# A change to a kernel

A Trainium2 kernel in Tile for eight cores. Each change is traced through the code before it is run; then its result is given, and at the end why.

## The inputs

From the reference program:

~~~python
kernel_name = 'mk_adj_preln_d1_adj_r2_1bcdfb'
_drawn_inputs = setup_float32
def setup_float32(seed: int=0):
    np.random.seed(seed)
    _w = jnp.asarray
    def _rec_inputs():
        import jax
        import jax.numpy as jnp
        _gk = jax.random.key(0)
        x = 7.22e-05 + 1 * jax.random.normal(jax.random.fold_in(_gk, 1), (64, 128, 1024), jnp.float32)
        _a = jax.random.bernoulli(jax.random.fold_in(_gk, 2), 0.015625, (128, 128))
        _a = jnp.logical_or(_a, jnp.swapaxes(_a, -1, -2))
        _a = jnp.logical_or(_a, jnp.eye(128, dtype=bool))
        _af = _a.astype(jnp.float32)
        _af = _af * jax.random.uniform(jax.random.fold_in(_gk, 3), (128, 128), jnp.float32, 0.05, 0.27663)
        adj = _af
        return (x, adj)
    x, adj = _rec_inputs()
    def _L0_gnn_setup():
        import jax, jax.numpy as jnp
        import numpy as np
        N, B, T = (1024, 16, 128)
        key = jax.random.key(0)
        k1, k2, k3, k4 = jax.random.split(key, 4)
        x = jax.random.normal(k1, (B, T, N), dtype=jnp.float32)
        weight = jax.random.normal(k2, (T, T), dtype=jnp.float32) * (1.0 / np.sqrt(T))
        bias = jax.random.normal(k3, (T,), dtype=jnp.float32) * 0.01
        u = jax.random.uniform(k4, (N * N, 2), dtype=jnp.float32, minval=1e-06, maxval=1.0 - 1e-06)
        gumbel = -jnp.log(-jnp.log(u))
        return {'x': x, 'weight': weight, 'bias': bias, 'gumbel': gumbel}
    _L0_gnn_all = _L0_gnn_setup()
    _L0_gnn_in = {k: v for k, v in _L0_gnn_all.items() if k in ('bias', 'gumbel')}
    del _L0_gnn_all
    return {'x': x, 'adj': adj, 'L0_gnn_bias': _L0_gnn_in['bias'], 'L0_gnn_gumbel': _L0_gnn_in['gumbel']}
def setup_float32(seed=0):
    import zlib
    import numpy as np
    out = dict(_drawn_inputs(seed))
    spreads = {}
    factors = {'L0_gnn_bias': 6.086, 'L0_gnn_gumbel': 8.0}
    for name, (base, spread) in spreads.items():
        noise = np.random.default_rng([zlib.crc32(name.encode()), seed]).standard_normal(out[name].shape)
        drawn = base * np.exp(spread * noise) if base else spread * noise
        out[name] = jnp.asarray(drawn.astype(out[name].dtype))
    for name, factor in factors.items():
        out[name] = (out[name] * factor).astype(out[name].dtype)
    return out
def setup_inputs():
    return {k: jnp.asarray(v).astype(jnp.bfloat16) for k, v in setup_float32(0).items()}
~~~

## The kernel

This version passes the check below.

~~~python
import numpy as np
from concourse import mybir, bass
from concourse.libnrt import PhysicalAddress, get_dma_mask_from_physical, logical_to_physical_core_id
F32 = mybir.dt.float32
BF = mybir.dt.bfloat16
F16 = mybir.dt.float16
OP = mybir.AluOpType
AF = mybir.ActivationFunctionType
GROUPS = [list(range(8))]
BIG = 3.0e38
MAGIC = 1.5 * 2.0 ** 23
def input_shard_spec():
    return {"x": (("core_a", "core_b", "hbm"), None, None)}
def routes(arm):
    me = arm.logical % 8
    base = arm.logical - me
    phys = [logical_to_physical_core_id(base + r, arm.node_id_4, trn_type="TRN2") for r in range(8)]
    mask = get_dma_mask_from_physical(phys[me], phys[0])
    return me, PhysicalAddress.from_phys(phys[0], node_id=arm.node_id_4), mask
def kernel(tc, ins, outs):
    nc = tc.nc
    x, w, bias, gum = ins["x"], ins["adj"], ins["L0_gnn_bias"], ins["L0_gnn_gumbel"]
    out = outs[0]
    V, S, G, T = nc.vector, nc.scalar, nc.gpsimd, nc.tensor
    eye = np.eye(128, dtype=np.float32)
    idtab = nc.inline_tensor(eye)
    idctab = nc.inline_tensor(eye * np.float32(1.0 / 64e-12))
    negtab = nc.inline_tensor(eye * np.float32(-BIG))
    pid_sp, pid_v = nc.sync.partition_id(), nc.vector.partition_id()
    NP = 4
    NS = 5
    pcs = [slice(256 * p, 256 * p + 256) for p in range(NP)]
    with tc.sbuf_pool(name="sb", bufs=1) as P:
        X = P.tile([128, 8, 1024], BF, name="X")
        RECV = P.tile([128, 7, 8, 1024], BF, name="RECV")
        XW = P.tile([128, 8, 8, 128], BF, name="XW")
        WALL = P.tile([128, 8, 1024], BF, name="WALL")
        XR = P.tile([128, 2, 8, 64], BF, name="XR")
        XNALL = P.tile([128, 8, 128], BF, name="XNALL")
        DGA = P.tile([128, 8, 8], F32, name="DGA")
        NMW = RECV[:, 2, :, 0:512]
        NMALL = NMW.bitcast(F16)
        HX = P.tile([128, 3, 1024], BF, name="HX")
        H = [RECV[:, 6, b, :] for b in range(5)] + [HX[:, b, :] for b in range(3)]
        def scratch(slot, kb, n, dt):
            v = RECV[:, slot - 1, :, :].rearrange("p u n -> p (u n)")[:, 512 * kb:512 * kb + n * (2 if dt is F32 else 1)]
            return v.bitcast(dt) if dt is not BF else v
        early = tc.psum_pool(name="ps", bufs=1)
        PP = early.__enter__()
        n_ps = [0]
        def bank(tag, w=512, bufs=1):
            n_ps[0] += 1
            return PP.tile([128, w], F32, name=f"ps{n_ps[0]}", tag=tag, bufs=bufs)
        def ps():
            return bank("r", 1024, 2)
        Q0, Q1, H1 = slice(0, 256), slice(256, 512), slice(512, 1024)
        chunks = [(q, u) for q in (Q0, Q1, H1) for u in range(8)]
        groups = [((0,), 1, 4), ((0,), 4, 8), ((1,), 1, 4), ((1,), 4, 8)]
        groups += [(g, 1, 8) for g in ((2,), (3,), (4,), (5,), (6, 7), (8, 9), (10, 11, 12), (13, 14, 15), (16,), (17,), (18, 19), (20, 21), (22, 23))]
        groups = [(*g, k) for k, g in enumerate(groups)]
        with tc.manual_schedule(), tc.collective(replica_groups=GROUPS, shared_outs=[t[:] for t in (RECV, WALL, XR, XNALL, DGA)], sems=5 + NS + 4 + len(groups)) as cc:
            s_xr0, s_xr1, s_xn, s_d, s_loc = cc.sems[:5]
            s_n, s_w, s_out = cc.sems[5:5 + NS], cc.sems[5 + NS:9 + NS], cc.sems[9 + NS:]
            wsb = P.tile([128, 128], BF, name="wsb")
            idf = P.tile([128, 128], F32, name="idf")
            bsb = P.tile([128, 1], BF, name="bsb")
            grow = scratch(6, 0, 2048, BF).rearrange("p (j two) -> p j two", two=2)
            gcol = scratch(6, 4, 2048, BF).rearrange("p (c j two) -> p c j two", c=8, two=2)
            g3 = gum[:, :].rearrange("(i j) two -> i j two", j=1024)
            idc = P.tile([128, 128], F32, name="idc")
            negI = P.tile([128, 128], F32, name="negI")
            for h in range(2):
                nc.sync.dma_start(out=X[:, 0, 512 * h:512 * h + 512], in_=x[0, :, 512 * h:512 * h + 512])
            for b in range(1, 8):
                nc.sync.dma_start(out=X[:, b, :], in_=x[b, :, :])
                if b == 1:
                    nc.sync.dma_start(out=idf[:], in_=idtab[:, :])
                    nc.sync.dma_start(out=wsb[:], in_=w[:, :])
            nc.sync.dma_start(out=gcol, in_=g3[:, bass.ds(pid_sp * 128, 128), :].rearrange("(c p) j two -> p c j two", p=128))
            nc.sync.dma_start(out=grow, in_=g3[bass.ds(pid_sp * 128, 128), :, :])
            nc.sync.dma_start(out=idc[:], in_=idctab[:, :])
            nc.sync.dma_start(out=negI[:], in_=negtab[:, :])
            nc.sync.dma_start(out=bsb[:], in_=bias[:].rearrange("(p a) -> p a", a=1))
            onesb = P.tile([128, 128], BF, name="onesb")
            epst = P.tile([128, 1], F32, name="epst")
            EW = P.tile([128, 256], BF, name="EW")
            bsf = P.tile([128, 1], F32, name="bsf")
            idb = EW[:, 0:128]
            mhalf = P.tile([128, 1], F32, name="mhalf")
            m512 = P.tile([128, 1], F32, name="m512")
            quarter = P.tile([128, 128], F16, name="quarter")
            nI16 = P.tile([128, 128], F16, name="nI16")
            warm = P.tile([128, 1], F32, name="warm")
            G.memset(epst[:], 1e-5)
            G.memset(mhalf[:], -0.5)
            G.memset(onesb[:], 1.0)
            S.activation(warm[:], epst[:], AF.Sqrt)
            G.tensor_copy(out=EW[:, 0:128], in_=idf[:])
            G.tensor_copy(out=EW[:, 128:256], in_=wsb[:])
            G.memset(m512[:], -512.0)
            G.memset(quarter[:], 0.25 / 128)
            stat = P.tile([128, 8, 8], F32, name="stat")
            SS = P.tile([128, 8], F32, name="SS")
            RS = P.tile([128, 8], F32, name="RS")
            bst = P.tile([128, 2, 6], F32, name="bst")
            scr = scratch(4, 8, 1024, BF)
            sc2 = scratch(4, 10, 1024, BF)
            EWB = P.tile([128, 8, 256], BF, name="EWB")
            SD = P.tile([128, 3], F32, name="SD")
            xs_ps = [bank(t) for t in ("a0", "a1", "m1", "m2")]
            st = lambda b, k: stat[:, b, k:k + 1]
            def stats(b):
                if b == 7:
                    V.bn_stats(out=bst[:, 0, :], in_=X[:, b, 0:512])
                    V.bn_stats(out=bst[:, 1, :], in_=X[:, b, 512:1024])
                elif b == 0:
                    V.tensor_scalar(scr[:, 0:512], X[:, b, 0:512], 1.0, 0.0, OP.mult, OP.add, accum_out=st(b, 0))
                    V.tensor_scalar(scr[:, 512:1024], X[:, b, 512:1024], 1.0, 0.0, OP.mult, OP.add, accum_out=st(b, 2))
                else:
                    V.tensor_scalar(scr, X[:, b, :], 1.0, 0.0, OP.mult, OP.add, accum_out=st(b, 0))
            def stats2(b):
                if b == 7:
                    V.bn_aggr(out=stat[:, b, 5:7], in_=bst[:])
                    S.activation(SD[:, 2:3], st(b, 6), AF.Sqrt, bias=epst[:], scale=1.0)
                    return
                if b == 0:
                    V.tensor_scalar(st(b, 1), st(b, 0), st(b, 2), -1.0 / 1024, OP.add, OP.mult)
                else:
                    V.tensor_scalar(st(b, 1), st(b, 0), -1.0 / 1024, None, OP.mult)
                S.activation(sc2, X[:, b, :], AF.Square, bias=st(b, 1), scale=1.0, accum_out=SS[:, b:b + 1])
                if b >= 5:
                    S.activation(SD[:, b - 5:b - 4], SS[:, b:b + 1], AF.Sqrt, bias=epst[:], scale=1.0 / 1024)
                elif b in (1, 3, 4):
                    n = 1 if b == 4 else 2
                    r = RS[:, b + 1 - n:b + 1]
                    G.tensor_scalar(r, SS[:, b + 1 - n:b + 1], 1.0 / 1024, 1e-5, OP.mult, OP.add)
                    G.tensor_tensor(r, r, mhalf[:].to_broadcast([128, n]), OP.pow)
                    for k in {1: (0, 1), 3: (2,), 4: (4,)}[b]:
                        G.tensor_scalar(EWB[:, k, 0:128], idb, RS[:, k:k + 1], None, OP.mult)
            def relu(b):
                V.tensor_scalar(H[b], X[:, b, :], st(b, 1), 0.0, OP.add, OP.max)
            def diag(b):
                V.tensor_scalar(EWB[:, b, 0:128], idb, RS[:, b:b + 1], None, OP.mult)
            def norm(b):
                hb = H[b].rearrange("p (k s h f) -> p h k s f", k=2, s=4, h=2)
                for q in range(4):
                    T.matmul(xs_ps[q][:, 0:256], lhsT=EWB[:, b, 0:128], rhs=hb[:, q // 2, q % 2], start=(b == 0), stop=(b == 7))
            spare = ps()
            def keep_warm(n, rhs):
                for k in range(n):
                    T.matmul(spare[:, 0:512], lhsT=onesb[:], rhs=rhs, start=True, stop=True)
            def xw_mm(b):
                xw_ps = ps()
                for c in range(8):
                    T.matmul(xw_ps[:, 128 * c:128 * c + 128], lhsT=H[b][:, 128 * c:128 * c + 128], rhs=EWB[:, b, 128:256], start=True, stop=True)
                return xw_ps
            def xw_evac(b, xw_ps, eng="S"):
                o, i = XW[:, :, b, :], xw_ps[:].rearrange("p (c o) -> p c o", c=8)
                if eng == "S":
                    S.activation(o, i, AF.Copy)
                else:
                    V.tensor_copy(out=o, in_=i)
            xws = {}
            for b in range(7):
                stats(b)
                if b == 6:
                    diag(3)
                    stats2(b)
                    norm(2)
                    norm(3)
                if b >= 1:
                    relu(b - 1)
                if b < 6:
                    stats2(b)
                keep_warm(4 if b < 4 else 2 if b < 6 else 0, X[:, b, 0:512])
                if b == 3:
                    norm(0)
                    norm(1)
            stats(7)
            V.reciprocal(RS[:, 5:6], SD[:, 0:1])
            stats2(7)
            diag(5)
            relu(6)
            V.tensor_scalar(st(7, 1), st(7, 5), -1.0, None, OP.mult)
            V.reciprocal(RS[:, 6:7], SD[:, 1:2])
            V.reciprocal(RS[:, 7:8], SD[:, 2:3])
            diag(6)
            h7, x7 = [t.rearrange("p (s h f) -> p h s f", s=8, h=2) for t in (H[7], X[:, 7, :])]
            for h in range(2):
                V.tensor_scalar(h7[:, h], x7[:, h], st(7, 1), 0.0, OP.add, OP.max)
            S.activation(EWB[:, 7, 0:128], idb, AF.Copy, scale=RS[:, 7:8])
            for b in range(4, 8):
                norm(b)
            xp = P.tile([128, 1024], BF, name="xp")
            for h, sem in enumerate((s_xr0, s_xr1)):
                V.tensor_copy(out=xp[:, 512 * h:512 * h + 256], in_=xs_ps[2 * h][:, 0:256])
                S.activation(xp[:, 512 * h + 256:512 * h + 512], xs_ps[2 * h + 1][:, 0:256], AF.Copy)
                inc = cc.remote_dma_broadcast_einops(XR[:, h], xp[:, 512 * h:512 * h + 512].rearrange("p (s f) -> p s f", s=8), remote_sem=sem, rearrange="R p S f -> S p R f")
                cc.wait_inc(sem, inc, acquire=[XR[:, h]])
            for k in range(2):
                S.activation(EWB[:, k, 128:256], EW[:, 128:256], AF.Copy, scale=RS[:, k:k + 1])
            S.activation(bsf[:], bsb[:], AF.Copy)
            xb = P.tile([128, 256], BF, name="xb")
            S.activation(xb[:], X[:, 0, Q0], AF.Identity, bias=bsf[:], scale=1.0)
            keep_warm(2, xp[:, 0:512])
            xws[0] = xw_mm(0)
            Dcol = scratch(5, 0, 1024, F32).rearrange("p (c s) -> p c s", c=8)
            Drow = scratch(5, 8, 1024, F32)
            M = scratch(5, 12, 1024, F32)
            G.tensor_tensor(Drow, grow[:, :, 1], grow[:, :, 0], OP.subtract)
            V.tensor_tensor(Dcol, gcol[:, :, :, 1], gcol[:, :, :, 0], OP.subtract)
            for k in (2, 3):
                V.tensor_scalar(EWB[:, k, 128:256], EW[:, 128:256], RS[:, k:k + 1], None, OP.mult)
            xw_evac(0, xws[0])
            spare = bank("m2")
            xa_ps = bank("m1")
            xaT = xa_ps[:, 0:128]
            for h in range(2):
                for r in range(8):
                    T.matmul(xa_ps[64 * h:64 * h + 64, 0:128], lhsT=XR[:, h, r, :], rhs=idb, start=(r == 0), stop=(r == 7))
            dts = [bank("a0"), bank("a1")]
            for c in range(8):
                T.transpose(dts[c // 4][:, 128 * (c % 4):128 * (c % 4) + 128], Dcol[:, c, :], idf[:])
            sq = P.tile([128, 128], BF, name="sq")
            XAT = P.tile([128, 128], BF, name="XAT")
            DG = P.tile([128, 128], BF, name="DG")
            nr = P.tile([128, 4], F32, name="nr")
            S.activation(sq[:], xaT, AF.Square, accum_out=nr[:, 0:1])
            V.tensor_copy(out=XAT[:], in_=xaT)
            S.activation(nr[:, 1:2], nr[:, 0:1], AF.Sqrt)
            V.reciprocal(nr[:, 2:3], nr[:, 1:2])
            V.tensor_scalar(DG[:], idc[:], nr[:, 2:3], None, OP.min)
            xnp = xa_ps[:, 256:384]
            T.matmul(xnp, lhsT=XAT[:], rhs=DG[:], start=True, stop=True)
            xws[1] = xw_mm(1)
            keep_warm(4, xp[:, 0:512])
            xn = P.tile([128, 128], BF, name="xn")
            V.tensor_copy(out=xn[:], in_=xnp)
            inc = cc.remote_dma_broadcast_einops(XNALL[:], xn[:], remote_sem=s_xn, repeat="R p f -> S p R f")
            cc.wait_inc(s_xn, inc, acquire=[XNALL[:]])
            xw_evac(1, xws[1])
            for h in range(2):
                V.tensor_tensor(M[:, 512 * h:512 * h + 512], Drow[:, 512 * h:512 * h + 512], dts[h][:], OP.min)
            V.tensor_tensor(M[:, bass.ds(pid_v * 128, 128)], M[:, bass.ds(pid_v * 128, 128)], negI[:], OP.add)
            S.activation(nI16[:], idf[:], AF.Copy, scale=-1.0)
            cos = [bank("a0"), bank("a1")]
            nm = P.tile([128, 1024], BF, name="nm")
            cosq = [cos[p % 2][:, 256 * (p // 2):256 * (p // 2) + 256] for p in range(NP)]
            def cosine(p):
                T.matmul(cosq[p], lhsT=xn[:], rhs=XNALL[:, 2 * p:2 * p + 2, :], start=True, stop=True)
            for k in range(4, 8):
                S.activation(EWB[:, k, 128:256], EW[:, 128:256], AF.Copy, scale=RS[:, k:k + 1])
            VP = P.tile([128, 512], F16, name="VP")
            nmT = P.tile([128, 8, 128], F16, name="nmT")
            tps = [bank("m1")[:].bitcast(BF), bank("m2")[:].bitcast(BF)]
            def compare(p):
                V.scalar_tensor_tensor(nm[:, pcs[p]], cosq[p], 1.0, M[:, pcs[p]], OP.mult, OP.is_gt)
            pieces = [(slice(128 * p, 128 * p + 128), slice(256 * p, 256 * p + 128), slice(256 * p + 128, 256 * p + 256)) for p in range(3)]
            pieces += [(slice(384 + 64 * h, 448 + 64 * h), slice(768 + 128 * h, 832 + 128 * h), slice(832 + 128 * h, 896 + 128 * h)) for h in range(2)]
            def pack(p):
                ks, fst, snd = pieces[p]
                V.scalar_tensor_tensor(VP[:, ks], nm[:, fst], -1.0 / 2048, nm[:, snd], OP.mult, OP.add)
                inc = cc.remote_dma_broadcast_einops(NMW[:, :, ks], VP[:, ks].bitcast(BF), remote_sem=s_n[p], repeat="R p f -> S p R f")
                cc.wait_inc(s_n[p], inc, acquire=[NMW[:, :, ks]])
            def transpose(h):
                for c in range(4 * h, 4 * h + 4):
                    T.transpose(tps[h][:, 128 * (c % 4):128 * (c % 4) + 128], nm[:, 128 * c:128 * c + 128], idb)
                S.activation(nmT[:, 4 * h:4 * h + 4, :].rearrange("p c s -> p (c s)"), tps[h][:, 0:512], AF.Copy)
            A = P.tile([128, 1024], BF, name="A")
            def edges(h):
                a, d = [t.rearrange("p (g k n) -> p k g n", g=2, k=2)[:, h] for t in (A[:], Drow)]
                V.tensor_tensor(a, cos[h][:].rearrange("p (g n) -> p g n", g=2), d, OP.is_gt)
            cosine(0)
            cosine(1)
            compare(0)
            xws[2] = xw_mm(2)
            xw_evac(2, xws[2])
            pack(0)
            cosine(2)
            compare(1)
            compare(2)
            xws[3] = xw_mm(3)
            cosine(3)
            pack(1)
            transpose(0)
            compare(3)
            pack(2)
            pack(3)
            pack(4)
            transpose(1)
            edges(0)
            edges(1)
            xw_evac(3, xws[3])
            xws[4] = xw_mm(4)
            C2 = P.tile([128, 1024], BF, name="C2")
            W = P.tile([128, 1024], BF, name="W")
            CB = P.tile([128, 512], F16, name="CB")
            c_ps = [bank(t) for t in ("m1", "m2", "a0", "a1")]
            def send_w(i, sl, local=None):
                inc = cc.remote_dma_broadcast_einops(WALL[:, :, sl], W[:, sl], remote_sem=s_w[i], repeat="R p f -> S p R f", local_sem=local)
                cc.wait_inc(s_w[i], inc, acquire=[WALL[:, :, sl]])
            def common(p):
                ks = pieces[p][0]
                n = ks.stop - ks.start
                cp = c_ps[p][:, 0:n]
                T.matmul(cp, lhsT=onesb[:], rhs=quarter[:, 0:n], start=True, stop=False)
                for c in range(8):
                    T.matmul(cp, lhsT=nmT[:, c, :], rhs=NMALL[:, c, ks], start=False, stop=(c == 7))
                V.tensor_scalar(CB[:, ks], cp, MAGIC, -MAGIC, OP.add, OP.add)
            def first(p):
                ks, fst, snd = pieces[p]
                cp = c_ps[p][:, 0:ks.stop - ks.start]
                T.matmul(cp, lhsT=nI16[:], rhs=CB[:, ks], start=False, stop=True, skip_group_check=True)
                if p < 3:
                    S.activation(C2[:, snd], CB[:, ks], AF.Square)
                S.activation(C2[:, fst], cp, AF.Square, bias=m512[:], scale=2048.0)
            def weights(p):
                sl = slice(pieces[p][1].start, pieces[p][2].stop)
                V.tensor_tensor(W[:, sl], C2[:, sl], A[:, sl], OP.mult)
            def degree(c):
                T.matmul(dg_ps[:, c:c + 1], lhsT=W[:, 128 * c:128 * c + 128], rhs=onesb[:, 0:1], start=True, stop=True)
            common(0)
            common(1)
            first(0)
            common(2)
            weights(0)
            send_w(0, Q0)
            first(1)
            c_ps.append(bank("m1"))
            common(3)
            common(4)
            dg_ps = bank("m2")
            first(2)
            c3 = C2[:, 768:1024].rearrange("p (h k n) -> p k h n", h=2, k=2)[:, 1]
            cb3 = CB[:, 384:512].rearrange("p (h n) -> p h n", h=2)
            V.tensor_tensor(c3, cb3, cb3, OP.mult)
            first(3)
            first(4)
            weights(1)
            weights(2)
            send_w(1, slice(512, 576))
            weights(3)
            weights(4)
            spare = bank("a1")
            keep_warm(1, xp[:, 0:512])
            for c in range(8):
                degree(c)
            dg = P.tile([128, 8], F32, name="dg")
            V.tensor_scalar(dg[:], dg_ps[:, 0:8], 1e-30, None, OP.add)
            inc = cc.remote_dma_broadcast_einops(DGA[:], dg[:], remote_sem=s_d, repeat="R p f -> S p R f")
            cc.wait_inc(s_d, inc, acquire=[DGA[:]])
            send_w(2, Q1, s_loc)
            send_w(3, slice(576, 1024), s_loc)
            xws[5] = xw_mm(5)
            xw_evac(4, xws[4])
            xw_evac(5, xws[5])
            keep_warm(2, xp[:, 0:512])
            xws[6] = xw_mm(6)
            xws[7] = xw_mm(7)
            keep_warm(1, xp[:, 0:512])
            DALL = P.tile([128, 8], F32, name="DALL")
            dd = P.tile([128, 3, 8], F32, name="dd")
            V.reduce_sum(out=dd[:, 0, :], in_=DGA[:].rearrange("p r c -> p c r"), axis=mybir.AxisListType.X)
            V.reciprocal(dd[:, 1, :], dd[:, 0, :])
            S.activation(dd[:, 2, :], dd[:, 1, :], AF.Sqrt)
            V.scalar_tensor_tensor(DALL[:], dd[:, 0, :], 2.5, dd[:, 2, :], OP.is_gt, OP.mult)
            DALLB = P.tile([128, 8], BF, name="DALLB")
            V.scalar_tensor_tensor(DALLB[:], dd[:, 0, :], 2.5, dd[:, 2, :], OP.is_gt, OP.mult)
            DB = P.tile([128, 1024], BF, name="DB")
            def scale_w(sl, c, eng):
                if eng == "G":
                    G.tensor_scalar(WALL[:, c, sl], WALL[:, c, sl], DALL[:, c:c + 1], None, OP.mult)
                elif eng == "S":
                    S.activation(WALL[:, c, sl], WALL[:, c, sl], AF.Copy, scale=DALL[:, c:c + 1])
                else:
                    V.tensor_scalar(WALL[:, c, sl], WALL[:, c, sl], DALL[:, c:c + 1], None, OP.mult)
            def dinv_bcast(c0, c1, db_ps):
                for c in range(c0, c1):
                    k = 128 * (c - c0)
                    T.matmul(db_ps[:, k:k + 128], lhsT=DALLB[:, c:c + 1].to_broadcast([128, 128]), rhs=idb, start=True, stop=True)
                S.activation(DB[:, 128 * c0:128 * c1], db_ps[:, 0:128 * (c1 - c0)], AF.Copy)
            scale_w(Q0, 0, "V")
            for c in (1, 2, 3, 4, 5, 6, 7):
                scale_w(Q0, c, {1: "S", 4: "S", 2: "G"}.get(c, "V"))
            cnt0 = P.tile([128, 1], BF, name="cnt0")
            def compute(i):
                sl, u = chunks[i]
                n = sl.stop - sl.start
                mp = bank(("a0", "a1", "m1", "m2")[i % 4])
                for c in (0, 1, 3, 5, 4, 6, 2, 7):
                    if i == 0 and c == 3:
                        dinv_bcast(0, 2, bank("m1"))
                    T.matmul(mp[:, 0:n], lhsT=XW[:, c, u, :], rhs=WALL[:, c, sl], start=(c == 0), stop=(c == 7))
                if i == 0:
                    V.tensor_copy(out=cnt0[:], in_=DB[:, 0:1])
                tmp = P.tile([128, 512], BF, name=f"tmp{u}_{sl.start}", tag="tmp", bufs=4)
                V.tensor_tensor(tmp[:, 0:n], mp[:, 0:n], DB[:, sl], OP.mult)
                if i == 0:
                    V.tensor_tensor(X[:, u, sl], tmp[:, 0:n], xb[:], OP.add)
                else:
                    V.scalar_tensor_tensor(X[:, u, sl], tmp[:, 0:n], bsf[:], X[:, u, sl], OP.add, OP.add)
            def deliver(gs):
                for arm in tc.SwitchCoreId([mybir.EngineType.Pool], n=512):
                    me, pa, mask = routes(arm)
                    for g in gs:
                        ids, ra, rb, k = groups[g]
                        if me == 0:
                            for i in ids:
                                sl, u = chunks[i]
                                units = sum(16 if r < 4 else 8 for r in range(ra, rb))
                                cc.wait_inc(s_out[k], units, acquire=[RECV[:, ra - 1:rb - 1, u, sl]])
                        elif ra <= me < rb:
                            for i in ids:
                                sl, u = chunks[i]
                                cc.remote_dma_fused([bass.RemoteDMATransfer(dma_engine_mask=mask, srcs=[X[:, u, sl]], dsts=[bass.Dst(RECV[:, me - 1, u, sl], rid=pa.rid, pnc=pa.pnc, write_sem=s_out[k].sem)])])
            compute(0)
            xw_evac(6, xws[6])
            xw_evac(7, xws[7])
            for i in range(1, 4):
                compute(i)
            for c in range(8):
                scale_w(Q1, c, "S")
            for i in range(4, 8):
                compute(i)
            dinv_bcast(2, 4, bank("m1"))
            for c in range(8):
                scale_w(H1, c, "S")
            for i in range(8, 16):
                compute(i)
            dinv_bcast(4, 8, bank("m1"))
            for i in range(16, len(chunks)):
                compute(i)
            deliver(range(len(groups)))
            cc.wait_inc(s_loc, 2 * nc.gpsimd.remote_dma_broadcast_local_sem_inc, acquire_for_writing=[W[:, 256:1024]], block_collective=True)
            early.__exit__(None, None, None)
        pid = nc.partition_id()
        with tc.If(pid == 0):
            o4 = out[:, :, :].rearrange("(r b) o d -> o r b d", r=8)
            for ids, ra, rb, k in groups:
                for i in ids:
                    sl, u = chunks[i]
                    if ra == 1:
                        (nc.sync if i == 0 else nc.gpsimd).dma_start(out=o4[:, 0, u, sl], in_=X[:, u, sl])
                for i in ids:
                    sl, u = chunks[i]
                    nc.sync.dma_start(out=o4[:, ra:rb, u, sl], in_=RECV[:, ra - 1:rb - 1, u, sl])
~~~

## The check

Each version is built for the chip and then run in the instruction-level simulator with its race detector on. The run must end, and the outputs must be finite and agree with the reference within bounds. A version can fail by a data race, a semaphore race, a deadlock, NaN or inf, wrong values, a read of memory that it has not written, or a refusal by the build. The simulator fills memory that was never written with NaN and refuses most reads of bytes that still belong to an earlier tile. Tile gives a tile its slot at its first write; tiles of one tag take their slots in the order in which the code first writes them, while other ready work may be reordered; a deadlock over slots is found when the kernel is built. The race detector takes semaphore waits and drains, with what follows from them, as order. Queue order serves between TensorE's matmuls and transposes, except in the row-tile case below; on another engine it does not order a compute instruction's write after an earlier compute instruction's read, whatever the distance. It also counts as data races, when nothing orders them, two engines on one PSUM bank and 32-partition quadrant, reads included; two matmuls from different row tiles of one tiling mode into one bank and quadrant; and two Pool instructions in which different Q7 cores both read or both write the same 16 partitions, the cores being counted from each operand's start partition. A wait on an engine's compute instruction covers its earlier compute instructions. Most reads of SBUF or PSUM bytes last written under another tensor's name are refused, padding included.

## Change 1, to the kernel above

~~~diff
--- before.py
+++ after.py
@@ -37,11 +37,12 @@
         WALL = P.tile([128, 8, 1024], BF, name="WALL")
         XR = P.tile([128, 2, 8, 64], BF, name="XR")
         XNALL = P.tile([128, 8, 128], BF, name="XNALL")
-        DGA = P.tile([128, 8, 8], F32, name="DGA")
+        DGA = P.tile([128, 8, 2], F32, name="DGA")
         NMW = RECV[:, 2, :, 0:512]
         NMALL = NMW.bitcast(F16)
-        HX = P.tile([128, 3, 1024], BF, name="HX")
-        H = [RECV[:, 6, b, :] for b in range(5)] + [HX[:, b, :] for b in range(3)]
+        HX = P.tile([128, 4, 1024], BF, name="HX")
+        Drow = P.tile([128, 1024], F32, name="Drow")
+        H = [RECV[:, 6, b, :] for b in range(4)] + [HX[:, b, :] for b in range(4)]
         def scratch(slot, kb, n, dt):
             v = RECV[:, slot - 1, :, :].rearrange("p u n -> p (u n)")[:, 512 * kb:512 * kb + n * (2 if dt is F32 else 1)]
             return v.bitcast(dt) if dt is not BF else v
@@ -205,9 +206,9 @@
             keep_warm(2, xp[:, 0:512])
             xws[0] = xw_mm(0)
             Dcol = scratch(5, 0, 1024, F32).rearrange("p (c s) -> p c s", c=8)
-            Drow = scratch(5, 8, 1024, F32)
             M = scratch(5, 12, 1024, F32)
-            G.tensor_tensor(Drow, grow[:, :, 1], grow[:, :, 0], OP.subtract)
+            Dct = scratch(5, 4, 1024, F32)
+            G.tensor_tensor(Drow[:], grow[:, :, 1], grow[:, :, 0], OP.subtract)
             V.tensor_tensor(Dcol, gcol[:, :, :, 1], gcol[:, :, :, 0], OP.subtract)
             for k in (2, 3):
                 V.tensor_scalar(EWB[:, k, 128:256], EW[:, 128:256], RS[:, k:k + 1], None, OP.mult)
@@ -229,6 +230,8 @@
             V.tensor_copy(out=XAT[:], in_=xaT)
             S.activation(nr[:, 1:2], nr[:, 0:1], AF.Sqrt)
             V.reciprocal(nr[:, 2:3], nr[:, 1:2])
+            for h in range(2):
+                S.activation(Dct[:, 512 * h:512 * h + 512], dts[h][:], AF.Copy)
             V.tensor_scalar(DG[:], idc[:], nr[:, 2:3], None, OP.min)
             xnp = xa_ps[:, 256:384]
             T.matmul(xnp, lhsT=XAT[:], rhs=DG[:], start=True, stop=True)
@@ -267,8 +270,11 @@
                     T.transpose(tps[h][:, 128 * (c % 4):128 * (c % 4) + 128], nm[:, 128 * c:128 * c + 128], idb)
                 S.activation(nmT[:, 4 * h:4 * h + 4, :].rearrange("p c s -> p (c s)"), tps[h][:, 0:512], AF.Copy)
             A = P.tile([128, 1024], BF, name="A")
-            def edges(h):
-                a, d = [t.rearrange("p (g k n) -> p k g n", g=2, k=2)[:, h] for t in (A[:], Drow)]
+            AT = P.tile([128, 1024], BF, name="AT")
+            def edges(p):
+                V.tensor_tensor(A[:, pcs[p]], cosq[p], Drow[:, pcs[p]], OP.is_gt)
+            def edges_in(h):
+                a, d = [t.rearrange("p (g k n) -> p k g n", g=2, k=2)[:, h] for t in (AT[:], Dct)]
                 V.tensor_tensor(a, cos[h][:].rearrange("p (g n) -> p g n", g=2), d, OP.is_gt)
             cosine(0)
             cosine(1)
@@ -288,14 +294,14 @@
             pack(3)
             pack(4)
             transpose(1)
-            edges(0)
-            edges(1)
+            edges_in(0)
+            edges_in(1)
             xw_evac(3, xws[3])
-            xws[4] = xw_mm(4)
             C2 = P.tile([128, 1024], BF, name="C2")
             W = P.tile([128, 1024], BF, name="W")
             CB = P.tile([128, 512], F16, name="CB")
-            c_ps = [bank(t) for t in ("m1", "m2", "a0", "a1")]
+            c_r = ps()
+            c_ps = [bank("m1"), bank("m2"), c_r[:, 0:512]]
             def send_w(i, sl, local=None):
                 inc = cc.remote_dma_broadcast_einops(WALL[:, :, sl], W[:, sl], remote_sem=s_w[i], repeat="R p f -> S p R f", local_sem=local)
                 cc.wait_inc(s_w[i], inc, acquire=[WALL[:, :, sl]])
@@ -314,43 +320,55 @@
                 if p < 3:
                     S.activation(C2[:, snd], CB[:, ks], AF.Square)
                 S.activation(C2[:, fst], cp, AF.Square, bias=m512[:], scale=2048.0)
-            def weights(p):
-                sl = slice(pieces[p][1].start, pieces[p][2].stop)
-                V.tensor_tensor(W[:, sl], C2[:, sl], A[:, sl], OP.mult)
-            def degree(c):
-                T.matmul(dg_ps[:, c:c + 1], lhsT=W[:, 128 * c:128 * c + 128], rhs=onesb[:, 0:1], start=True, stop=True)
+            T0 = P.tile([128, 256], BF, name="T0")
+            junk = scratch(5, 0, 256, BF)
+            DS = P.tile([128, 8], F32, name="DS")
+            PAY = P.tile([128, 2], F32, name="PAY")
+            G.memset(PAY[:], 0.0)
+            def degree(sl, k):
+                V.scalar_tensor_tensor(junk[:, 0:sl.stop - sl.start], C2[:, sl], 1.0, AT[:, sl], OP.mult, OP.mult, accum_out=DS[:, k:k + 1])
             common(0)
+            edges(0)
             common(1)
             first(0)
+            edges(1)
             common(2)
-            weights(0)
+            G.tensor_tensor(T0[:], C2[:, Q0], AT[:, Q0], OP.mult)
+            V.tensor_tensor(W[:, Q0], C2[:, Q0], A[:, Q0], OP.mult)
             send_w(0, Q0)
             first(1)
-            c_ps.append(bank("m1"))
+            c_ps += [bank("m1"), c_r[:, 512:1024]]
             common(3)
             common(4)
-            dg_ps = bank("m2")
             first(2)
             c3 = C2[:, 768:1024].rearrange("p (h k n) -> p k h n", h=2, k=2)[:, 1]
             cb3 = CB[:, 384:512].rearrange("p (h n) -> p h n", h=2)
-            V.tensor_tensor(c3, cb3, cb3, OP.mult)
+            G.tensor_tensor(c3, cb3, cb3, OP.mult)
             first(3)
             first(4)
-            weights(1)
-            weights(2)
-            send_w(1, slice(512, 576))
-            weights(3)
-            weights(4)
+            S.activation(T0[:], T0[:], AF.Copy, accum_out=DS[:, 0:1])
+            degree(Q1, 1)
+            degree(slice(512, 768), 2)
+            G.tensor_tensor(W[:, 256:384], C2[:, 256:384], A[:, 256:384], OP.mult)
+            send_w(1, slice(256, 384))
+            degree(slice(768, 1024), 3)
+            V.tensor_scalar(DS[:, 4:5], DS[:, 1:2], DS[:, 2:3], DS[:, 0:1], OP.add, OP.add)
+            V.tensor_scalar(DS[:, 5:6], DS[:, 3:4], DS[:, 4:5], 1e-30, OP.add, OP.add)
+            V.tensor_scalar(DS[:, 6:7], DS[:, 3:4], DS[:, 4:5], 2.5, OP.add, OP.is_gt)
+            V.reciprocal(DS[:, 7:8], DS[:, 5:6])
+            S.activation(PAY[:, 0:1], DS[:, 7:8], AF.Sqrt, scale=DS[:, 6:7])
+            S.activation(PAY[:].bitcast(BF)[:, 3:4], DS[:, 7:8], AF.Sqrt, scale=DS[:, 6:7])
+            inc = cc.remote_dma_broadcast_einops(DGA[:], PAY[:], remote_sem=s_d, repeat="R p f -> S p R f")
+            cc.wait_inc(s_d, inc, acquire=[DGA[:]])
+            edges(2)
+            edges(3)
+            V.tensor_tensor(W[:, 384:512], C2[:, 384:512], A[:, 384:512], OP.mult)
+            send_w(2, slice(384, 512), s_loc)
+            V.tensor_tensor(W[:, H1], C2[:, H1], A[:, H1], OP.mult)
+            send_w(3, H1, s_loc)
             spare = bank("a1")
             keep_warm(1, xp[:, 0:512])
-            for c in range(8):
-                degree(c)
-            dg = P.tile([128, 8], F32, name="dg")
-            V.tensor_scalar(dg[:], dg_ps[:, 0:8], 1e-30, None, OP.add)
-            inc = cc.remote_dma_broadcast_einops(DGA[:], dg[:], remote_sem=s_d, repeat="R p f -> S p R f")
-            cc.wait_inc(s_d, inc, acquire=[DGA[:]])
-            send_w(2, Q1, s_loc)
-            send_w(3, slice(576, 1024), s_loc)
+            xws[4] = xw_mm(4)
             xws[5] = xw_mm(5)
             xw_evac(4, xws[4])
             xw_evac(5, xws[5])
@@ -358,26 +376,20 @@
             xws[6] = xw_mm(6)
             xws[7] = xw_mm(7)
             keep_warm(1, xp[:, 0:512])
-            DALL = P.tile([128, 8], F32, name="DALL")
-            dd = P.tile([128, 3, 8], F32, name="dd")
-            V.reduce_sum(out=dd[:, 0, :], in_=DGA[:].rearrange("p r c -> p c r"), axis=mybir.AxisListType.X)
-            V.reciprocal(dd[:, 1, :], dd[:, 0, :])
-            S.activation(dd[:, 2, :], dd[:, 1, :], AF.Sqrt)
-            V.scalar_tensor_tensor(DALL[:], dd[:, 0, :], 2.5, dd[:, 2, :], OP.is_gt, OP.mult)
-            DALLB = P.tile([128, 8], BF, name="DALLB")
-            V.scalar_tensor_tensor(DALLB[:], dd[:, 0, :], 2.5, dd[:, 2, :], OP.is_gt, OP.mult)
+            DALL = [DGA[:, c, 0:1] for c in range(8)]
+            DALLB = DGA[:].rearrange("p c f -> p (c f)").bitcast(BF)
             DB = P.tile([128, 1024], BF, name="DB")
             def scale_w(sl, c, eng):
                 if eng == "G":
-                    G.tensor_scalar(WALL[:, c, sl], WALL[:, c, sl], DALL[:, c:c + 1], None, OP.mult)
+                    G.tensor_scalar(WALL[:, c, sl], WALL[:, c, sl], DALL[c], None, OP.mult)
                 elif eng == "S":
-                    S.activation(WALL[:, c, sl], WALL[:, c, sl], AF.Copy, scale=DALL[:, c:c + 1])
+                    S.activation(WALL[:, c, sl], WALL[:, c, sl], AF.Copy, scale=DALL[c])
                 else:
-                    V.tensor_scalar(WALL[:, c, sl], WALL[:, c, sl], DALL[:, c:c + 1], None, OP.mult)
+                    V.tensor_scalar(WALL[:, c, sl], WALL[:, c, sl], DALL[c], None, OP.mult)
             def dinv_bcast(c0, c1, db_ps):
                 for c in range(c0, c1):
                     k = 128 * (c - c0)
-                    T.matmul(db_ps[:, k:k + 128], lhsT=DALLB[:, c:c + 1].to_broadcast([128, 128]), rhs=idb, start=True, stop=True)
+                    T.matmul(db_ps[:, k:k + 128], lhsT=DALLB[:, 4 * c + 3:4 * c + 4].to_broadcast([128, 128]), rhs=idb, start=True, stop=True)
                 S.activation(DB[:, 128 * c0:128 * c1], db_ps[:, 0:128 * (c1 - c0)], AF.Copy)
             scale_w(Q0, 0, "V")
             for c in (1, 2, 3, 4, 5, 6, 7):
~~~

### Trace

1. Hunks in order.
- `DGA` shrinks to [128,8,2] F32. `HX` grows to four rows, and `H` keeps b=0..3 in `RECV[:,6]` and b=4..7 in `HX`. `Drow` becomes its own tile.
- `Dct = scratch(5,4,1024,F32)` is new, filled by two ScalarE copies from `dts`.
- `edges(p)` writes `A` per quarter; `edges_in(h)` writes `AT`.
- `xw_mm(4)` moves later. `c_r = ps()` (tag r) serves pieces 2 and 4; m1 and m2 serve 0, 3 and 1.
- Degrees come from `C2*AT` through `T0`, `junk`, `DS`, `PAY`; the matmul degree is gone. Sends 1, 2, 3 become 256:384, 384:512, H1.
- `DALL` and `DALLB` become views of `DGA`.

2. Is the row sum over `AT` the same degree? Formerly `degree(c)` summed W over this core's rows, giving partial column sums, and eight cores were added. Now node i needs the sum over j of C2[j,i]·A[j,i]. `Dcol[p,c,s]` is D[128c+p, own s]; its transpose at column 128c+p is D[j,i], copied whole into `Dct`. With h=0, `edges_in` takes columns 0:256 and 512:768, which are `cosq[0]` and `cosq[2]` in `cos[0]`; h=1 takes the others from `cos[1]`. The cosine products commute with the same contraction order. `nm` tests against min(D, Dᵀ), so it is symmetric and so are the common counts. Both decodings of a piece give exact integers before squaring: cp = 0.25 + snd − fst/2048. The sum is the same.

3. Do the four parts cover all columns? `T0` covers 0:256, `degree(Q1,1)` 256:512, then 512:768 and 768:1024. `DS[4]=DS1+DS2+DS0`, `DS[5]=DS3+DS4+1e-30`, `DS[6]=(DS3+DS4)>2.5`, `DS[7]=1/DS5`. Sqrt(DS7·DS6) is dinv or 0; a zero degree gives 1e30·0=0, finite. The squares and 0/1 factors fit the bf16 outputs without new rounding, and each `accum_out` is F32. This assumes that `accum_out` of `scalar_tensor_tensor` with mult, mult adds its results; the Trainium skill does not say which operation that builder uses, so some doubt remains.

4. Payload layout. `PAY` is 8 bytes, or four bf16. `G.memset(PAY[:], 0.0)` writes all of it; `[:,0:1]` takes the F32 value and bf16 element 3 the narrow one, on a 2-byte start, which the skill page "SBUF — State Buffer" allows. In `DGA` viewed as 32 bf16, rank c's narrow value is 4c+3: c=0 gives 3, c=7 gives 31. This matches `dinv_bcast`. `DGA[:,c,0:1]` is an F32 pointer scalar, legal on the three engines. No NaN bytes travel.

5. RECV hazard on core 0. A peer may write `RECV[:, me-1, u, sl]` once it has core 0's Q0 weights and `DGA`. What does core 0 still touch in RECV after sending `PAY`? `edges(2)` and `edges(3)` read `Drow`, now private. `xw_mm(4)` to `xw_mm(7)` read `HX[:,0..3]`. `xw_mm(3)` reads `RECV[:,6,3]` on TensorE before the `common` matmuls that lead to C2 and `DS`, and a wait on those covers it. `junk` is exactly `RECV[:,4,0,0:256]`, rank 5's first chunk, but `degree(...,3)` both writes it and supplies `DS[3]`, needed for `PAY`. `Dct` (kb 4..8) is last read by `edges_in`, needed by `degree`. `M` (kb 12..16) is last read by `compare(3)`, and `NMALL` by `common(4)`, both upstream of C2. All are closed.

6. Scratch overlap within slot 5: Dcol 0..4 KiB, Dct 4..8, M 12..16; `junk` reuses Dcol's first 512 bytes after the transposes. All of it is under RECV's name, so no foreign-name read occurs.

7. PSUM: a0, a1, m1, m2 are one bank each and r is two slots of two, eight in all. In the r tag, first writes run xws2, xws3, `c_r` (at `common(2)`), xws4, xws5. `c_r` needs xws2 evacuated, done before `pack(0)`. xws4 needs `xw_evac(3)`, earlier in the code. xws5 needs `c_r` free, last read in `first(4)`. Then `xw_evac(4)` and `xw_evac(5)` free slots for xws6 and xws7. Second m1 at `common(3)` follows `first(0)`. `spare=bank("a1")` follows `edges(3)`, the last reader of `cos[1]`. No slot cycle appears.

8. Bank sharing: ScalarE's `Dct` copies and VectorE's `M` minimum read the same `dts` banks. Both are accesses of one tensor, and per-bank dependencies of two engines serialize them. Pieces 2 and 4 occupy separate banks of `c_r`.

9. GpSimd additions: `T0`, `c3`, `W[:,256:384]` use SBUF operands over all 128 partitions; none touches PSUM. `W[:,256:384]` needs `first(1)` and `edges(1)`, both earlier. If the waits block the Pool queue, every core has already issued its own send 0 before waiting, so no cross-core cycle forms.

10. Weight sends cover 0:256, 256:384, 384:512, 512:1024 without gap. H1 needs `A` from `edges(2)` and `edges(3)`, issued before. `s_loc` still gets two increments against `2 * ...local_sem_inc`. `W` and `PAY` are not rewritten after their sends.

11. Space in bytes per partition, 32-byte padded. X, RECV, XW, WALL: 163840. XR, XNALL, DGA: 168000. HX, Drow: 180288. Constants, from wsb to warm: 183552. stat, SS, RS, bst, EWB, SD: 188064. xp, xb: 190624. sq, XAT, DG, nr, xn: 191680. nm, VP, nmT: 196800. A, AT: 200896. C2, W, CB: 206016. T0, DS, PAY: 206592. DB, cnt0: 208672. Four tmp slots: 212768. The usable space is about 208 KiB, so very little remains. The build fits only if next to nothing unseen is reserved.

12. Weighing: no ordering, value or slot fault was found. The riskiest new access is `junk` in rank 5's landing area, closed by `DS[3]` feeding `PAY`. The remaining doubts are the narrow margin and the accumulate operation of `degree`. The forecast is a pass.

Verdict before the run: it passes the check (chance of passing: 77 in 100).

### Result

The version passed the check.

## Why change 1 passed

A near version failed with a data race:

~~~text
concourse.bass_interp.WorkerRaceCondition: Worker process crashed during simulation: 1 (exit code 1)
Worker 1 raised bass_rust.RaceCondition: Multi-core race on RECV_105: prior op issued by core 0, current op issued by core 5 (detected on core 0)
WRITE(RECV_105) without proper synchronization with prior op READ(RECV_105) which is core 0 DVE instruction #73, but this WRITE is only synchronized with core 0 DVE instructions through #72.
Prior Instruction I-533 : DVE TensorTensor out=[dt.bfloat16@A_379_set+512:[[1024, 128], [1, 256]]] in=[dt.float32@ps12_368_set+256:[[512, 128], [1, 256]], dt.float32@RECV_105_set+18944:[[28672, 128], [1, 256]]] op=AluOpType.is_gt  layer=timed_kernel
[cut]
~~~

From that version to this one:

~~~diff
--- before.py
+++ after.py
@@ -41,6 +41,7 @@
         NMW = RECV[:, 2, :, 0:512]
         NMALL = NMW.bitcast(F16)
-        HX = P.tile([128, 3, 1024], BF, name="HX")
-        H = [RECV[:, 6, b, :] for b in range(5)] + [HX[:, b, :] for b in range(3)]
+        HX = P.tile([128, 4, 1024], BF, name="HX")
+        Drow = P.tile([128, 1024], F32, name="Drow")
+        H = [RECV[:, 6, b, :] for b in range(4)] + [HX[:, b, :] for b in range(4)]
         def scratch(slot, kb, n, dt):
             v = RECV[:, slot - 1, :, :].rearrange("p u n -> p (u n)")[:, 512 * kb:512 * kb + n * (2 if dt is F32 else 1)]
@@ -206,8 +207,7 @@
             xws[0] = xw_mm(0)
             Dcol = scratch(5, 0, 1024, F32).rearrange("p (c s) -> p c s", c=8)
-            Drow = scratch(5, 8, 1024, F32)
             M = scratch(5, 12, 1024, F32)
             Dct = scratch(5, 4, 1024, F32)
-            G.tensor_tensor(Drow, grow[:, :, 1], grow[:, :, 0], OP.subtract)
+            G.tensor_tensor(Drow[:], grow[:, :, 1], grow[:, :, 0], OP.subtract)
             V.tensor_tensor(Dcol, gcol[:, :, :, 1], gcol[:, :, :, 0], OP.subtract)
             for k in (2, 3):
@@ -322,5 +322,5 @@
                 S.activation(C2[:, fst], cp, AF.Square, bias=m512[:], scale=2048.0)
             T0 = P.tile([128, 256], BF, name="T0")
-            junk = P.tile([128, 256], BF, name="junk")
+            junk = scratch(5, 0, 256, BF)
             DS = P.tile([128, 8], F32, name="DS")
             PAY = P.tile([128, 2], F32, name="PAY")
~~~

A core may write into core 0's `RECV` once it holds core 0's Q0 weights and `DGA`. Core 0 therefore must not read the Q0 columns of a landing area as scratch after whatever produces `PAY`. The change moves three reads past that point: `edges(2)`, `edges(3)` and `xw_mm(4)`.

`Drow = P.tile([128, 1024], F32, name="Drow")` keeps the first two off `RECV`. In the near version `Drow` was `scratch(5, 8, 1024, F32)`. The message's fp32 offset 18944 is byte 75776, that is 65536 + 8192 + 2048, so it is `Drow[:, 512:768]`. The output `A+512` also identifies `edges(2)`. Those bytes are `RECV[:, 4, 5, 0:512]`, where core 5 lands chunk u=5. Core 5's write was ordered through DVE #72, likely the reciprocal behind `PAY`, while the read was #73.

In the starting kernel `Drow` also lay in `RECV`, but `edges` came before the weights and before the column sums over all of `W` that fed `DGA`.

`H[4]` in `HX` likewise keeps the late `xw_mm(4)` off `RECV[:, 6, 4]`; no run shows that fault alone. The check states the rule and the message shows it at work: a wait on an engine's compute instruction covers that instruction and its earlier compute ones, and a later read on the same engine is left open.

On a chip. No chip run of this version is shown, and a pass in the simulator leaves that open.

The trace in hindsight. The forecast was right. Step 5 decided it: it asked what core 0 still touches in `RECV` after `PAY`, and closed `Drow` ("now private"), `HX`, `junk`, `Dct`, `M` and `NMALL`. 

Step 12 ranks `junk` as riskiest, while the near run shows the moved `Drow` read was the sharper risk. The space sum recounts to 212768 bytes of about 208 KiB, with very little spare. A private `junk` would add 512 and exceed that.

Step 3's accumulate operation was a guess, which the run's values support. Step 11's unseen reservation is settled by the build. Step 9's "If the waits block the Pool queue" was also a guess: by default `cc.wait_inc` holds no engine.

To carry over. When a change sends a peer-releasing payload earlier, list every access to the peers' landing buffer, and check that each feeds the payload or is a compute instruction's that precedes, on its own engine, a compute instruction that does. Any access that now comes later needs another order, or memory that the payload does not release, such as private memory.
